# A change to a kernel

A Trainium2 kernel in raw Bass. Each change is traced through the code before it is run; then its result is given, and at the end why.

## The kernel

This version passes the check below. Parts that the changes do not touch are left out, as marked.

~~~python
from contextlib import ExitStack
import numpy as np
import concourse.bass as bass
from concourse import mybir
ALU = mybir.AluOpType
ACT = mybir.ActivationFunctionType
AX = mybir.AxisListType
F32 = mybir.dt.float32
F32R = mybir.dt.float32r
I32 = mybir.dt.int32
P = 128
def build_block(nc, S, x, x_t, w_in, b_in, Wo, bo, m_col_in, router_t, gate_up, down, shared_gate, shared_up,
                shared_down, out):
    _, NT, D = x.shape
    HEADS = 16
    HD = D // HEADS
    _, E, F2 = gate_up.shape
    F = F2 // 2
    SF = shared_gate.shape[1]
    T = NT * P
    Q = 4
    NQ = NT // Q
    QB = S // P // Q
    KC = SF // P
    NG = -(-(NT + E - 1) // Q)
    SLOTS = NG * Q
    QKV = 3 * D
    W = D + 1
    QRING = 2
    RING = 3
    EPS = 1e-5
    YRING = 4
    REG = T + P
    KEY0 = P - 1
    FAR = float(2 ** 18)
    FLOOR = 1e-24
    TINY = 1e-30
    APART = 1e-12
    assert D == P and F == P and QB == 2 and NG == 12 and KC == 4 and NQ == 8 and E * REG < FAR
    x_slots = nc.dram_tensor("x_slots", (E * REG, W), F32, kind="Internal").ap()
    y_slots = nc.dram_tensor("y_slots", (SLOTS * P, D), F32, kind="Internal").ap()
    with ExitStack() as ctx:
        def sb(name, shape, dt=F32):
            return ctx.enter_context(nc.sbuf_tensor(name, shape, dt))
        def sem(name):
            return ctx.enter_context(nc.semaphore(name))
        xres = sb("xres", [P, NT, D])
        h_rows = sb("h_rows", [P, NT, W])
        hT = sb("hT", [P, 2, T], F32R)
        hT_full = sb("hT_full", [P, T])
        st1 = sb("st1", [P, NT, 6])
        mv1 = sb("mv1", [P, NT, 2])
        rs1 = sb("rs1", [P, NT])
        nm2 = sb("nm2", [P, NT])
        st2 = sb("st2", [P, NT, 6])
        mv2 = sb("mv2", [P, NT, 2])
        rs2 = sb("rs2", [P, NT])
        w_o = sb("w_o", [P, D])
        ident = sb("ident", [P, P])
        before = sb("before", [P, P])
        ones = sb("ones", [P, P])
        eps_col = sb("eps_col", [P, 1])
        zero_col = sb("zero_col", [P, 1])
        slot_col = sb("slot_col", [P, 1])
        slot_row = sb("slot_row", [P, 1])
        floor_col = sb("floor_col", [P, 1])
        floor_neg = sb("floor_neg", [P, 1])
        rwT = sb("rwT", [P, E])
        sgT = sb("sgT", [P, 2, SF], F32R)
        suT = sb("suT", [P, 2, SF], F32R)
        sdT = sb("sdT", [P, KC * D])
        w_gu = sb("w_gu", [P, E, F2])
        w_dn = sb("w_dn", [P, E, D])
        sg_act = sb("sg_act", [P, 2, 512])
        s_act = sb("s_act", [P, 2, 512])
        far = sb("far", [P, Q, E])
        place_of = sb("place_of", [P, Q, E])
        near = sb("near", [P, Q])
        hot = sb("hot", [P, NQ, E, Q])
        from_slot = sb("from_slot", [P, NQ, Q])
        y_row = sb("y_row", [P, NT], I32)
        incl = sb("incl", [P, 2, E, Q])
        offs = sb("offs", [P, E, Q])
        rank = sb("rank", [P, Q])
        run_mask = sb("run_mask", [P, E, Q])
        seen = sb("seen", [P, NQ + 1, E])
        pos = sb("pos", [P, NT], I32)
        first_row = sb("first_row", [P, E])
        e_no = sb("e_no", [P, E])
        tot_i = sb("tot_i", [P, E], I32)
        til_i = sb("til_i", [P, E], I32)
        til = sb("til", [P, E])
        til_end = sb("til_end", [P, E])
        row_a = sb("row_a", [P, E])
        last_row = sb("last_row", [P, E])
        here_e = sb("here_e", [P, E])
        past = sb("past", [P, E])
        slot_e = sb("slot_e", [P, 1])
        slot_a = sb("slot_a", [P, 1])
        used = sb("used", [P, 1])
        slot_cols = sb("slot_cols", [P, 2])
        table = sb("table", [1, 2, SLOTS], I32)
        with ExitStack() as attention:
            def sb_a(name, shape, dt=F32):
                return attention.enter_context(nc.sbuf_tensor(name, shape, dt))
# ... lines 106 to 123 left out
            bo_two = sb_a("bo_two", [2, Q, D], F32R)
            two_col = sb_a("two_col", [2, 1])
            ones_r = sb_a("ones_r", [2, P], F32R)
        xg = sb("xg", [P, SLOTS, W])
        logit = sb("logit", [P, SLOTS])
        logit_silu = sb("logit_silu", [P, SLOTS])
        logit_inv = sb("logit_inv", [P, SLOTS])
        esc = sb("esc", [P, SLOTS])
        xgT = sb("xgT", [P, 2, Q * P])
        eg_act = sb("eg_act", [P, 2, Q, F])
        e_act = sb("e_act", [P, 2, Q, F])
        e_actT = sb("e_actT", [P, 2, Q * P])
        yg = sb("yg", [P, YRING, Q, D])
        offs_all = sb("offs_all", [P, NQ, E, Q])
        bank = [ctx.enter_context(nc.psum_tensor(f"bank{i}", [P, 512], F32)) for i in range(4)]
        pair = ctx.enter_context(nc.psum_tensor("quad_banks", [P, 4, 512], F32))
        ps_hT, ps_qy, ps_vk, ps_log = bank
        ps_gT, ps_aT, ps_yg = bank[3], bank[1], bank[2]
        Y_BANK = [bank[n] for n in (1, 0, 0, 1, 0, 1, 0, 1)]
        ld_x = [sem(f"ld_x{c}") for c in range(NQ)]
        ld_xt = [sem(f"ld_xt{c}") for c in range(NQ)]
        ld_wg, ld_wd, ld_m = sem("ld_wg"), sem("ld_wd"), sem("ld_m")
        ld_b, ld_bo, ld_wo, ld_wa = sem("ld_b"), sem("ld_bo"), sem("ld_wo"), sem("ld_wa")
        ld_rw, ld_sg, ld_su, ld_sd = sem("ld_rw"), sem("ld_sg"), sem("ld_su"), sem("ld_sd")
        k_col, k_id, k_pool, k_ids = sem("k_col"), sem("k_id"), sem("k_pool"), sem("k_ids")
        z_done, zero_st = sem("z_done"), sem("zero_st")
        dch = sem("dch")
        ach = sem("ach")
        m_step, mask_rdy = sem("m_step"), sem("mask_rdy")
        var1, std1, rstd1 = sem("var1"), sem("std1"), sem("rstd1")
        wc_mm, wc_rdy, bo_rdy = sem("wc_mm"), sem("wc_rdy"), sem("bo_rdy")
        hT_mm, hT_sb = sem("hT_mm"), sem("hT_sb")
        qkv_mm, qkv_sb, sq_done = sem("qkv_mm"), sem("qkv_sb"), sem("sq_done")
        ssum, floored, nrm, rn_rdy = sem("ssum"), sem("floored"), sem("nrm"), sem("rn_rdy")
        v_rdy, q_rdy = sem("v_rdy"), sem("q_rdy")
        vk_mm, vkm_rdy, wb_mm, wb_rdy = sem("vk_mm"), sem("vkm_rdy"), sem("wb_mm"), sem("wb_rdy")
        qT_mm, qT_sb, y_mm, x1_rdy = sem("qT_mm"), sem("qT_sb"), sem("y_mm"), sem("x1_rdy")
        var2, std2, rstd2, h_rdy = sem("var2"), sem("std2"), sem("rstd2"), sem("h_rdy")
        w_hi, w_lo, log_mm = sem("w_hi"), sem("w_lo"), sem("log_mm")
        hT_hi_rdy, hT_rdy = sem("hT_hi_rdy"), sem("hT_rdy")
        cnt_rdy, seen_rdy, base_mm, pos_rdy = sem("cnt_rdy"), sem("seen_rdy"), sem("base_mm"), sem("pos_rdy")
        tot_mm, cols_rdy, cols_mm, table_rdy = sem("tot_mm"), sem("cols_rdy"), sem("cols_mm"), sem("table_rdy")
        scat = [sem("scat0"), sem("scat1")]
        s_gu_mm, s_silu, s_act_rdy, s_dn_mm = sem("s_gu_mm"), sem("s_silu"), sem("s_act_rdy"), sem("s_dn_mm")
        y_free = sem("y_free")
        xg_ld = [sem(f"xg_ld{g}") for g in range(NG)]
        logit_rdy, logit_act, esc_rdy = sem("logit_rdy"), sem("logit_act"), sem("esc_rdy")
        gT_mm, gT_sb, e_gu_mm, e_silu, e_act_rdy = (
            sem("gT_mm"), sem("gT_sb"), sem("e_gu_mm"), sem("e_silu"), sem("e_act_rdy"))
        aT_mm, aT_sb, e_dn_mm, yg_rdy = sem("aT_mm"), sem("aT_sb"), sem("e_dn_mm"), sem("yg_rdy")
        y_st = [sem(f"y_st{i}") for i in range(YRING)]
        y_row_rdy = sem("y_row_rdy")
        back = [sem("back0"), sem("back1")]
        fin, out_st = sem("fin"), sem("out_st")
        block = ctx.enter_context(nc.Block())
        def tiles(c):
            return range(Q * c, Q * c + Q)
        table_cols = table[:].rearrange("o a n -> o (a n)")
        def gate_up_banks(par):
            return pair[:, 2 * par:2 * par + 2, :].rearrange("p a (b n) -> p (a b) n", b=2)
        def log_bank(c):
            return ps_vk if c in (5, 7) else ps_log
        def slot_values(which, g, engine, top):
            _, vals = nc.values_load_multi_w_load_instructions(
                table_cols[0:1, which * SLOTS + g * Q:which * SLOTS + g * Q + Q], engines=(engine,), min_val=0,
                max_val=top, skip_runtime_bounds_check_because="VectorE made them of counts and ranks in range")
            return vals
        @block.sync
        def _(sp):
            for c in range(NQ):
                sp.dma_start(xT[:, 512 * c:512 * c + 512], x_t[:, 512 * c:512 * c + 512]).then_inc(ld_xt[c], 16)
                sp.dma_start(xres[:, Q * c:Q * c + Q, :], x[:, Q * c:Q * c + Q, :]).then_inc(ld_x[c], 16)
                if c == 0:
                    sp.dma_start(b_qkv[:], b_in.partition_broadcast(P)).then_inc(ld_b, 16)
            sp.dma_start(w_sh[:, 0], shared_gate).then_inc(ld_sg, 16)
            sp.dma_start(w_sh[:, 1], shared_up).then_inc(ld_su, 16)
            sp.wait_ge(z_done, 1)
            heads_of = x_slots.rearrange("(e r) d -> r e d", e=E)
            sp.dma_start(heads_of[0:P], zeros[:]).then_inc(zero_st, 16)
            sp.dma_start(sdT[:], shared_down).then_inc(ld_sd, 16)
            sp.dma_start(w_gu[:], gate_up).then_inc(ld_wg, 16)
            sp.dma_start(w_dn[:], down).then_inc(ld_wd, 16)
            def load(g):
                first = slot_values(0, g, mybir.EngineType.SP, E * REG - P)
                if g == 0:
                    sp.wait_ge(zero_st, 16)
                    for landed in scat:
                        sp.wait_ge(landed, 16 * NT // 2)
                for j in range(Q):
                    sp.dma_start(xg[:, g * Q + j, :], x_slots[bass.ds(first[j], P), :]).then_inc(xg_ld[g], 16)
            def store(g):
                sp.wait_ge(yg_rdy, g + 1)
                sp.dma_start(y_slots[g * Q * P:(g + 1) * Q * P, :].rearrange("(j p) d -> p j d", p=P), yg[:, g % YRING]
                             ).then_inc(y_st[g % YRING], 16)
# ... lines 218 to 221 left out
                store(g)
            for c in range(0, NQ, 2):
                sp.wait_ge(fin, c + 1)
                sp.dma_start(out[:, Q * c:Q * c + Q, :], xres[:, Q * c:Q * c + Q, :]).then_inc(out_st, 16)
            sp.wait_ge(out_st, 16 * NQ)
        @block.gpsimd
        def _(pool):
            g = nc.gpsimd
            g.memset(zero_col[:], 0.0).then_inc(k_col, 1)
            g.memset(eps_col[:], EPS)
            g.memset(floor_col[:], FLOOR)
            g.memset(floor_neg[:], -FLOOR)
            g.memset(ident[:], 0.0)
            g.memset(before[:], 1.0)
            g.memset(ones[:], 1.0)
            g.memset(head_mask[:], 1.0)
            g.memset(two_col[:], 1.0)
            g.memset(run_mask[:], 1.0)
            g.memset(seen[:, 0], 0.0).then_inc(k_pool, 1)
            pool.wait_ge(k_pool, 1)
            g.affine_select(out=ident[:], in_=ident[:], compare_op=ALU.not_equal, fill=1.0, base=0,
                            pattern=[[-1, P]], channel_multiplier=1).then_inc(k_id, 1)
            g.affine_select(out=head_mask[:], in_=head_mask[:], compare_op=ALU.is_ge, fill=0.0, base=0,
                            pattern=[[-HD, HEADS], [0, HD]], channel_multiplier=1).then_inc(k_pool, 1)
            g.affine_select(out=before[:], in_=before[:], compare_op=ALU.is_gt, fill=0.0, base=0,
                            pattern=[[1, P]], channel_multiplier=-1)
            g.affine_select(out=two_col[:], in_=two_col[:], compare_op=ALU.is_gt, fill=0.0, base=0,
                            pattern=[[0, 1]], channel_multiplier=1)
            g.affine_select(out=run_mask[:], in_=run_mask[:], compare_op=ALU.not_equal, fill=0.0, base=0,
                            pattern=[[0, E], [1, Q]], channel_multiplier=0)
            pool.wait_ge(k_pool, 2)
            g.affine_select(out=head_mask[:], in_=head_mask[:], compare_op=ALU.is_ge, fill=0.0, base=HD - 1,
                            pattern=[[HD, HEADS], [0, HD]], channel_multiplier=-1).then_inc(k_pool, 1)
            g.iota(place_of[:], pattern=[[0, Q], [REG, E]], base=KEY0, channel_multiplier=0,
                   allow_small_or_imprecise_dtypes=True)
            g.iota(first_row[:], pattern=[[REG, E]], base=P, channel_multiplier=0,
                   allow_small_or_imprecise_dtypes=True)
            g.iota(e_no[:], pattern=[[1, E]], base=0, channel_multiplier=0, allow_small_or_imprecise_dtypes=True)
            g.iota(slot_col[:], pattern=[[0, 1]], base=0, channel_multiplier=1,
                   allow_small_or_imprecise_dtypes=True)
            g.iota(slot_row[:], pattern=[[0, 1]], base=0, channel_multiplier=P,
                   allow_small_or_imprecise_dtypes=True).then_inc(k_ids, 1)
            def scale_heads(c, col, r_col, done):
                pool.wait_ge(rn_rdy, c + 1)
                v = qkv[:, c % QRING, :, col:col + D].rearrange("p j (n d) -> p j n d", d=HD)
                r = rn[:, c % 2, :, r_col:r_col + HEADS].unsqueeze(3).broadcast_to([P, Q, HEADS, HD])
                g.tensor_tensor(v, v, r, ALU.mult).then_inc(done, 1)
            def scale_v(c):
                scale_heads(c, 2 * D, HEADS, v_rdy)
            def scale_q(c):
                scale_heads(c, 0, 0, q_rdy)
            def hT_lo(c):
                pool.wait_ge(hT_hi_rdy, c + 1)
                g.tensor_tensor(hT[:, 1, 512 * c:512 * c + 512], hT_full[:, 512 * c:512 * c + 512],
                                hT[:, 0, 512 * c:512 * c + 512].bitcast(F32), ALU.subtract).then_inc(hT_rdy, 1)
            def count(c):
                pool.wait_ge(cnt_rdy, c + 1)
                if c >= 1:
                    pool.wait_ge(seen_rdy, c)
                g.tensor_tensor(seen[:, c + 1], seen[:, c], incl[:, c % 2, :, Q - 1], ALU.add).then_inc(seen_rdy, 1)
            def scatter(t):
                if t % Q == 0:
                    pool.wait_ge(pos_rdy, t // Q + 1)
                if t >= 2:
                    pool.wait_ge(scat[t % 2], 16 * (t // 2))
                g.indirect_dma_start(out=x_slots, out_offset=bass.IndirectOffsetOnAxis(ap=pos[:, t:t + 1], axis=0),
                                     in_=h_rows[:, t, :], in_offset=None).then_inc(scat[t % 2], 16)
            scale_v(0)
# ... lines 290 to 354 left out
            pool.wait_ge(y_row_rdy, 1)
            for t in range(NT):
                if t >= 2:
                    pool.wait_ge(back[t % 2], 16 * (t // 2))
# ... lines 359 to 362 left out
        def _(act):
# ... lines 364 to 368 left out
            act.dma_start(rwT[:], router_t).then_inc(ld_rw, 16)
            act.wait_ge(ld_m, 16)
            act.wait_ge(k_col, 1)
            a.activation(m_tmp[:, 0:1], m_col[:], ACT.Exp, bias=zero_col[:], scale=-1.0).then_inc(ach, 1)
            act.wait_ge(m_step, 1)
            a.activation(m_tmp[:, 3:4], m_tmp[:, 2:3], ACT.Exp, bias=zero_col[:],
                         scale=-float(np.log(S))).then_inc(ach, 1)
            act.wait_ge(wc_mm, 1)
            a.copy(w_c[:], pair[:, 0, 0:QKV]).then_inc(wc_rdy, 1)
            act.wait_ge(k_id, 1)
            def std(dst, mv, var, done, c):
                t = slice(Q * c, Q * c + Q)
                act.wait_ge(var, c + 1)
                a.activation(dst[:, t], mv[:, t, 1], ACT.Sqrt, bias=eps_col[:], scale=1.0).then_inc(done, 1)
            def std_x(c):
                std(rs1, mv1, var1, std1, c)
            def std_h(c):
                std(rs2, mv2, var2, std2, c)
            def x1_copy(c):
                act.wait_ge(y_mm, c + 1)
                a.copy(xres[:, Q * c:Q * c + Q, :], ps_qy[:].rearrange("p (j d) -> p j d", d=D)).then_inc(x1_rdy, 1)
            def norm_h(c):
                act.wait_ge(rstd2, c + 1)
                act.wait_ge(x1_rdy, c + 1)
                for t in tiles(c):
                    last = a.activation(h_rows[:, t, 0:D], xres[:, t, :], ACT.Identity, bias=nm2[:, t:t + 1],
                                        scale=rs2[:, t:t + 1])
                last.then_inc(h_rdy, 1)
            def hT_copy(c):
                act.wait_ge(hT_mm, c + 1)
                a.copy(hT_full[:, 512 * c:512 * c + 512], ps_hT[:]).then_inc(hT_sb, 1)
            def hT_hi(c):
                act.wait_ge(hT_sb, c + 1)
                a.copy(hT[:, 0, 512 * c:512 * c + 512], hT_full[:, 512 * c:512 * c + 512]).then_inc(hT_hi_rdy, 1)
            def square(c):
                act.wait_ge(qkv_sb, 2 * (c + 1))
                if c >= 1:
                    act.wait_ge(ssum, c)
                a.activation(sq[:], qkv[:, c % QRING, :, 0:2 * D], ACT.Square).then_inc(sq_done, 1)
            def head_norms(c):
                act.wait_ge(ssum, c + 1)
                a.activation(ss[:, c % 2], ss[:, c % 2], ACT.Relu, bias=floor_neg[:], scale=1.0).then_inc(floored, 1)
                if c >= 2:
                    act.wait_ge(q_rdy, c - 1)
                act.wait_ge(floored, c + 1)
                a.activation(rn[:, c % 2], ss[:, c % 2], ACT.Sqrt, bias=floor_col[:], scale=1.0).then_inc(nrm, 1)
            def qT_copy(c):
                act.wait_ge(qT_mm, c + 1)
                if c >= RING:
                    act.wait_ge(y_mm, c - RING + 1)
                a.copy(qT[:, c % RING], ps_qy[:]).then_inc(qT_sb, 1)
            def wb_copy(b):
                act.wait_ge(wb_mm, b + 1)
                if b >= 2:
                    act.wait_ge(y_mm, QB * (b - 1))
                a.copy(wb[:, b % 2], ps_vk[:, D:2 * D]).then_inc(wb_rdy, 1)
            def weights_hi(n):
                act.wait_ge((ld_sg, ld_su)[n], 16)
                a.copy((sgT, suT)[n][:, 0], w_sh[:, n]).then_inc(w_hi, 1)
            def silu_shared(n):
                act.wait_ge(s_gu_mm, n + 1)
                a.activation(sg_act[:, n % 2], pair[:, 2 * (n % 2)], ACT.Silu).then_inc(s_silu, 1)
            def score_silu(g):
                act.wait_ge(logit_rdy, g + 1)
                here = slice(g * Q, g * Q + Q)
                a.activation(logit_silu[:, here], logit[:, here], ACT.Silu).then_inc(logit_act, 1)
            def rows_copy(g):
                act.wait_ge(gT_mm, g + 1)
                if g >= 2:
                    act.wait_ge(e_gu_mm, g - 1)
                a.copy(xgT[:, g % 2], ps_gT[:]).then_inc(gT_sb, 1)
            def gate(g):
                act.wait_ge(e_gu_mm, g + 1)
                if g >= 2:
                    act.wait_ge(e_act_rdy, g - 1)
                act.wait_ge(esc_rdy, g + 1)
                for j in range(Q):
                    last = a.activation(eg_act[:, g % 2, j], gate_up_banks(g % 2)[:, j, 0:F], ACT.Silu,
                                        scale=esc[:, g * Q + j:g * Q + j + 1])
                last.then_inc(e_silu, 1)
            def take_y(g):
                act.wait_ge(e_dn_mm, g + 1)
                if g >= YRING:
                    act.wait_ge(y_st[g % YRING], 16 * (g // YRING))
                a.copy(yg[:, g % YRING], ps_yg[:].rearrange("p (j d) -> p j d", d=D)).then_inc(yg_rdy, 1)
# ... lines 454 to 615 left out
        def _(dve):
            v = nc.vector
            links = [0]
            def link(ins):
                links[0] += 1
                ins.then_inc(dch, 1)
                dve.wait_ge(dch, links[0])
            def stats(c, st, mv, done):
                for t in tiles(c):
                    last = v.bn_stats(st[:, t, :], xres[:, t, :])
                link(last)
                for t in tiles(c):
                    last = v.bn_aggr(mv[:, t, :], st[:, t, :])
                last.then_inc(done, 1)
            def x_stats(c):
                dve.wait_ge(ld_x[c], 16)
                stats(c, st1, mv1, var1)
            def x_scales(c):
                t = slice(Q * c, Q * c + Q)
                dve.wait_ge(std1, c + 1)
                v.reciprocal(rs1[:, t], rs1[:, t]).then_inc(rstd1, 1)
            def x1_stats(c):
                dve.wait_ge(x1_rdy, c + 1)
                stats(c, st2, mv2, var2)
            def h_scales(c):
                t = slice(Q * c, Q * c + Q)
                dve.wait_ge(std2, c + 1)
                link(v.reciprocal(rs2[:, t], rs2[:, t]))
                v.scalar_tensor_tensor(out=nm2[:, t], in0=mv2[:, t, 0], scalar=-1.0, in1=rs2[:, t], op0=ALU.mult,
                                       op1=ALU.mult).then_inc(rstd2, 1)
            def take(c, h):
                if c == 0 and h == 0:
                    dve.wait_ge(ld_b, 16)
                if h == 0:
                    dve.wait_ge(rstd1, c + 1)
                    if c >= QRING:
                        dve.wait_ge(qT_mm, c - QRING + 1)
                        dve.wait_ge(vk_mm, c - QRING + 1)
                dve.wait_ge(qkv_mm, 2 * c + h + 1)
                for j in (2 * h, 2 * h + 1):
                    t = Q * c + j
                    last = v.scalar_tensor_tensor(out=qkv[:, c % QRING, j, :], in0=pair[:, j, 0:QKV],
                                                  scalar=rs1[:, t:t + 1], in1=b_qkv[:], op0=ALU.mult, op1=ALU.add)
                last.then_inc(qkv_sb, 1)
            def head_sums(c):
                dve.wait_ge(sq_done, c + 1)
                if c >= 2:
                    dve.wait_ge(nrm, c - 1)
                v.tensor_reduce(ss[:, c % 2], sq[:].rearrange("p j (n d) -> p j n d", d=HD), AX.X, ALU.add
                                ).then_inc(ssum, 1)
            def inv_norms(c):
                dve.wait_ge(nrm, c + 1)
                v.reciprocal(rn[:, c % 2], rn[:, c % 2]).then_inc(rn_rdy, 1)
            def mask_vk(b):
                if b == 0:
                    dve.wait_ge(mask_rdy, 1)
                dve.wait_ge(vk_mm, QB * (b + 1))
                if b >= 2:
                    dve.wait_ge(wb_mm, b - 1)
                v.tensor_tensor(vkm[:, b % 2], ps_vk[:, 0:D], head_mask[:], ALU.mult).then_inc(vkm_rdy, 1)
            def weights_lo(n):
                dve.wait_ge(w_hi, n + 1)
                w = (sgT, suT)[n]
                v.tensor_tensor(w[:, 1], w_sh[:, n], w[:, 0].bitcast(F32), ALU.subtract).then_inc(w_lo, 1)
            def choose(c):
                dve.wait_ge(log_mm, c + 1)
                logits = log_bank(c)[:, 0:Q * E].rearrange("p (t e) -> p t e", e=E)
                top = h_rows[:, Q * c:Q * c + Q, D]
                link(v.tensor_reduce(top, logits, AX.X, ALU.max))
                link(v.tensor_tensor(far[:], logits, top.unsqueeze(2).broadcast_to([P, Q, E]), ALU.is_lt))
                link(v.scalar_tensor_tensor(out=far[:], in0=far[:], scalar=FAR, in1=place_of[:], op0=ALU.mult,
                                            op1=ALU.add))
                link(v.tensor_reduce(near[:], far[:], AX.X, ALU.min))
                link(v.tensor_tensor(hot[:, c].rearrange("p e t -> p t e"), far[:],
                                     near[:].unsqueeze(2).broadcast_to([P, Q, E]), ALU.is_equal))
                if c >= 2:
                    dve.wait_ge(seen_rdy, c - 1)
                v.tensor_tensor_scan(incl[:, c % 2].rearrange("p e t -> p (e t)"),
                                     run_mask[:].rearrange("p e t -> p (e t)"),
                                     hot[:, c].rearrange("p e t -> p (e t)"), 0.0, ALU.mult, ALU.add).then_inc(cnt_rdy, 1)
            def place(c):
                dve.wait_ge(base_mm, c + 1)
                base = log_bank(c)[:, 128:128 + E]
                link(v.tensor_tensor(offs[:], incl[:, c % 2], base.unsqueeze(2).broadcast_to([P, E, Q]), ALU.add))
                link(v.tensor_tensor(offs[:], offs[:], hot[:, c], ALU.mult))
                link(v.tensor_reduce(rank[:], offs[:].rearrange("p e t -> p t e"), AX.X, ALU.add))
                v.tensor_tensor(pos[:, Q * c:Q * c + Q], rank[:], near[:], ALU.add).then_inc(pos_rdy, 1)
            def slot_rows():
                dve.wait_ge(tot_mm, 1)
                totals = ps_vk[:, 160:160 + E]
                link(v.tensor_scalar(tot_i[:], totals, float(P - 1), None, ALU.add))
                link(v.tensor_scalar(til_i[:], tot_i[:], P.bit_length() - 1, None, ALU.logical_shift_right))
                link(v.tensor_copy(til[:], til_i[:]))
                link(v.tensor_tensor_scan(til_end[:], ones[:, 0:E], til[:], 0.0, ALU.mult, ALU.add))
                link(v.scalar_tensor_tensor(out=last_row[:], in0=totals, scalar=0.0, in1=first_row[:], op0=ALU.add,
                                            op1=ALU.add))
                link(v.scalar_tensor_tensor(out=row_a[:], in0=til_end[:], scalar=float(-P), in1=last_row[:],
                                            op0=ALU.mult, op1=ALU.add))
                v.tensor_scalar(used[:], slot_col[:], til_end[:, E - 1:E], None, ALU.is_lt)
                link(v.tensor_scalar(past[:], til_end[:], slot_col[:], None, ALU.is_le))
                link(v.tensor_reduce(slot_e[:], past[:], AX.X, ALU.add))
                link(v.tensor_scalar(here_e[:], e_no[:], slot_e[:], None, ALU.is_equal))
                link(v.tensor_tensor(here_e[:], here_e[:], row_a[:], ALU.mult))
                link(v.tensor_reduce(slot_a[:], here_e[:], AX.X, ALU.add))
                v.tensor_scalar(slot_cols[:, 1:2], slot_e[:], float(E - 1), float(D), ALU.min, ALU.mult)
                v.scalar_tensor_tensor(out=slot_cols[:, 0:1], in0=slot_a[:], scalar=slot_row[:], in1=used[:],
                                       op0=ALU.add, op1=ALU.mult).then_inc(cols_rdy, 1)
            def take_table():
                dve.wait_ge(cols_mm, 1)
                v.tensor_copy(table[:].rearrange("o a n -> o (a n)"), ps_vk[0:1, 256:256 + 2 * SLOTS]
                              ).then_inc(table_rdy, 1)
            def y_rows():
                link(v.tensor_tensor(offs_all[:], hot[:], row_a[:].unsqueeze(1).unsqueeze(3).broadcast_to([P, NQ, E, Q]),
                                     ALU.mult))
                link(v.tensor_reduce(from_slot[:], offs_all[:].rearrange("p c e t -> p c t e"), AX.X, ALU.add))
                v.tensor_tensor(y_row[:], pos[:], from_slot[:].rearrange("p c t -> p (c t)"), ALU.subtract
                                ).then_inc(y_row_rdy, 1)
            def act_shared(n):
                dve.wait_ge(s_silu, n + 1)
                if n >= 2:
                    dve.wait_ge(s_dn_mm, n - 1)
                v.tensor_tensor(s_act[:, n % 2], pair[:, 2 * (n % 2) + 1], sg_act[:, n % 2], ALU.mult
                                ).then_inc(s_act_rdy, 1)
            def add_shared(c):
                dve.wait_ge(s_dn_mm, (c + 1) * KC)
                r = xres[:, Q * c:Q * c + Q, :]
                v.tensor_tensor(r, Y_BANK[c][:].rearrange("p (j d) -> p j d", d=D), r, ALU.add).then_inc(y_free, 1)
            def add_experts(c):
                for landed in back:
                    dve.wait_ge(landed, 16 * (Q // 2) * (c + 1))
                dve.wait_ge(y_free, c + 1)
                r = xres[:, Q * c:Q * c + Q, :]
                v.tensor_tensor(r, r, h_rows[:, Q * c:Q * c + Q, 0:D], ALU.add).then_inc(fin, 1)
            def score_logit(g):
                dve.wait_ge(xg_ld[g], 16 * Q)
                here = slice(g * Q, g * Q + Q)
                link(v.tensor_tensor(logit_inv[:, here], xg[:, here, D], xg[:, here, D], ALU.mult))
                link(v.tensor_scalar(logit_inv[:, here], logit_inv[:, here], TINY, APART, ALU.is_lt, ALU.mult))
                v.tensor_tensor(logit[:, here], logit_inv[:, here], xg[:, here, D], ALU.add).then_inc(logit_rdy, 1)
                dve.wait_ge(logit_rdy, g + 1)
                link(v.reciprocal(logit_inv[:, here], logit[:, here]))
            def score(g):
                dve.wait_ge(logit_act, g + 1)
                here = slice(g * Q, g * Q + Q)
                v.tensor_tensor(esc[:, here], logit_silu[:, here], logit_inv[:, here], ALU.mult).then_inc(esc_rdy, 1)
            def gated(g):
                dve.wait_ge(e_silu, g + 1)
                dve.wait_ge(esc_rdy, g + 1)
                if g >= 2:
                    dve.wait_ge(aT_mm, g - 1)
                for j in range(Q):
                    last = v.scalar_tensor_tensor(out=e_act[:, g % 2, j], in0=gate_up_banks(g % 2)[:, j, F:F2],
                                                  scalar=esc[:, g * Q + j:g * Q + j + 1], in1=eg_act[:, g % 2, j],
                                                  op0=ALU.mult, op1=ALU.mult)
                last.then_inc(e_act_rdy, 1)
            def turned_act(g):
                dve.wait_ge(aT_mm, g + 1)
                if g >= 2:
                    dve.wait_ge(e_dn_mm, g - 1)
                v.tensor_copy(e_actT[:, g % 2], ps_aT[:]).then_inc(aT_sb, 1)
            def scale_mask():
                dve.wait_ge(ach, 2)
                dve.wait_ge(k_pool, 3)
                v.tensor_scalar(head_mask[:], head_mask[:], m_tmp[:, 3:4], None, ALU.mult).then_inc(mask_rdy, 1)
            def bias_rows():
                dve.wait_ge(ld_bo, 16)
                dve.wait_ge(k_ids, 1)
                v.tensor_copy(ones_r[:], ones[0:2, :])
                link(v.tensor_copy(bo_top[:], bo_in[:]))
                link(v.tensor_scalar(bo_top[:].bitcast(F32), bo_top[:].bitcast(F32), two_col[:], None, ALU.mult))
                v.tensor_tensor(bo_two[:], bo_in[:].unsqueeze(1).broadcast_to([2, Q, D]),
                                bo_top[:].bitcast(F32).unsqueeze(1).broadcast_to([2, Q, D]), ALU.subtract
                                ).then_inc(bo_rdy, 1)
            v.memset(zeros[:], 0.0).then_inc(z_done, 1)
            dve.wait_ge(ach, 1)
            link(v.tensor_scalar(m_tmp[:, 1:2], m_tmp[:, 0:1], 1.0, None, ALU.add))
            v.reciprocal(m_tmp[:, 2:3], m_tmp[:, 1:2]).then_inc(m_step, 1)
            x_stats(0)
            x_stats(1)
            x_scales(0)
            x_stats(2)
            x_scales(1)
            take(0, 0)
            x_stats(3)
            take(0, 1)
            bias_rows()
            take(1, 0)
            x_stats(4)
            head_sums(0)
            take(1, 1)
            scale_mask()
            inv_norms(0)
            x_stats(5)
            head_sums(1)
            x_stats(6)
            inv_norms(1)
            x_stats(7)
            x_scales(2)
            x_scales(3)
            x_scales(4)
            x_scales(5)
            take(2, 0)
            mask_vk(0)
            take(2, 1)
# ... lines 820 to 980 left out
        def _(pe):
            te = nc.tensor
            def center_weights():
                pe.wait_ge(ld_wa, 16)
                te.matmul(pair[:, 0, 0:QKV], w_qkv[:, 0:D], w_qkv[:, D:D + QKV], start=True, stop=True
                          ).then_inc(wc_mm, 1)
            def free(after):
                if after:
                    pe.wait_ge(*after)
            def project(c, h, after=None):
                if c == 0 and h == 0:
                    pe.wait_ge(wc_rdy, 1)
                if h == 0:
                    pe.wait_ge(ld_xt[c], 16)
                free(after)
                for j in (2 * h, 2 * h + 1):
                    last = te.matmul(pair[:, j, 0:QKV], xT[:, P * (Q * c + j):P * (Q * c + j + 1)], w_c[:], start=True,
                                     stop=True)
                last.then_inc(qkv_mm, 1)
            def v_by_k(c, after=None):
                h = c % QB
                pe.wait_ge(v_rdy, c + 1)
                free(after)
                for j in range(Q):
                    last = te.matmul(ps_vk[:, 0:D], qkv[:, c % QRING, j, 2 * D:QKV], qkv[:, c % QRING, j, D:2 * D],
                                     start=(h == 0 and j == 0), stop=(h == QB - 1 and j == Q - 1))
                last.then_inc(vk_mm, 1)
            def fold_wo(b):
                if b == 0:
                    pe.wait_ge(ld_wo, 16)
                pe.wait_ge(vkm_rdy, b + 1)
                te.matmul(ps_vk[:, D:2 * D], vkm[:, b % 2], w_o[:], start=True, stop=True).then_inc(wb_mm, 1)
            def turn_q(c, after=None):
                if c == 0:
                    pe.wait_ge(k_id, 1)
                pe.wait_ge(q_rdy, c + 1)
                free(after)
                for j in range(Q):
                    last = te.transpose(ps_qy[:, P * j:P * j + P], qkv[:, c % QRING, j, 0:D], ident[:])
                last.then_inc(qT_mm, 1)
            def attend(c, after=None):
                if c == 0:
# ... lines 1023 to 1029 left out
                for j in range(Q):
                    last = te.matmul(ps_qy[:, P * j:P * j + P], qT[:, c % RING, P * j:P * j + P], wb[:, c // QB % 2],
                                     start=False, stop=(j == Q - 1))
                last.then_inc(y_mm, 1)
            def turn_h(c, after=None):
                pe.wait_ge(h_rdy, c + 1)
                free(after)
                for j, t in enumerate(tiles(c)):
                    last = te.transpose(ps_hT[:, P * j:P * j + P], h_rows[:, t, 0:D], ident[:])
                last.then_inc(hT_mm, 1)
            def route(c, after=None):
                if c == 0:
                    pe.wait_ge(ld_rw, 16)
                pe.wait_ge(hT_sb, c + 1)
                free(after)
                for j in range(Q):
                    last = te.matmul(log_bank(c)[:, E * j:E * j + E], hT_full[:, P * (Q * c + j):P * (Q * c + j + 1)],
                                     rwT[:], start=True, stop=True)
                last.then_inc(log_mm, 1)
            def count_before(c):
                pe.wait_ge(cnt_rdy, c + 1)
                to = log_bank(c)[:, 128:128 + E]
                mine = incl[:, c % 2, :, Q - 1]
                if c == 0:
                    te.matmul(to, before[:], mine, start=True, stop=True).then_inc(base_mm, 1)
                else:
                    te.matmul(to, before[:], mine, start=True, stop=False)
                    pe.wait_ge(seen_rdy, c)
                    te.matmul(to, ones[:], seen[:, c], start=False, stop=True).then_inc(base_mm, 1)
            def count_all(after):
                pe.wait_ge(seen_rdy, NQ)
                free(after)
                te.matmul(ps_vk[:, 160:160 + E], ones[:], seen[:, NQ], start=True, stop=True).then_inc(tot_mm, 1)
            def turn_table():
                pe.wait_ge(cols_rdy, 1)
                te.matmul(ps_vk[0:1, 256:256 + SLOTS], slot_cols[:, 0:1], ident[:, 0:SLOTS], start=True, stop=True)
                te.matmul(ps_vk[0:1, 256 + SLOTS:256 + 2 * SLOTS], slot_cols[:, 1:2], ident[:, 0:SLOTS], start=True,
                          stop=True).then_inc(cols_mm, 1)
            def split_product(to, lhs, rhs):
                te.matmul(to, lhs[:, 0], rhs[:, 0], start=True, stop=False)
                te.matmul(to, lhs[:, 0], rhs[:, 1], start=False, stop=False)
                return te.matmul(to, lhs[:, 1], rhs[:, 0], start=False, stop=True)
            def gate_up_shared(n, after=None):
                c, k = divmod(n, KC)
                if n == 0:
                    pe.wait_ge(w_lo, 2)
                pe.wait_ge(hT_rdy, c + 1)
                free(after)
                h = hT[:, :, 512 * c:512 * c + 512]
                split_product(pair[:, 2 * (k % 2)], sgT[:, :, P * k:P * k + P], h)
                split_product(pair[:, 2 * (k % 2) + 1], suT[:, :, P * k:P * k + P], h).then_inc(s_gu_mm, 1)
            def down_shared(n, after=None):
                c, k = divmod(n, KC)
                if n == 0:
                    pe.wait_ge(ld_sd, 16)
                pe.wait_ge(s_act_rdy, n + 1)
                free(after)
                for j in range(Q):
                    here = slice(P * j, P * j + P)
                    last = te.matmul(Y_BANK[c][:, here], s_act[:, n % 2, here], sdT[:, D * k:D * k + D],
                                     start=(k == 0 and j == 0), stop=(k == KC - 1 and j == Q - 1))
                last.then_inc(s_dn_mm, 1)
            gu_cols = w_gu[:].rearrange("p e c -> p (e c)")
            dn_cols = w_dn[:].rearrange("p e c -> p (e c)")
            held = {}
            def turn_rows(g, after=None):
                pe.wait_ge(xg_ld[g], 16 * Q)
                free(after)
                for j in range(Q):
                    mm = te.transpose(ps_gT[:, P * j:P * j + P], xg[:, g * Q + j, 0:D], ident[:])
                mm.then_inc(gT_mm, 1)
            def gate_up_experts(g, after=None):
                if g == 0:
                    pe.wait_ge(table_rdy, 1)
                    pe.wait_ge(ld_wg, 16)
                held[g] = slot_values(1, g, mybir.EngineType.PE, (E - 1) * D)
                pe.wait_ge(gT_sb, g + 1)
                free(after)
                for j in range(Q):
                    mm = te.matmul(gate_up_banks(g % 2)[:, j, :], xgT[:, g % 2, P * j:P * j + P],
                                   gu_cols[:, bass.ds(held[g][j] * 2, F2)], start=True, stop=True)
                mm.then_inc(e_gu_mm, 1)
            def turn_act(g, after=None):
                pe.wait_ge(e_act_rdy, g + 1)
                free(after)
                for j in range(Q):
                    mm = te.transpose(ps_aT[:, P * j:P * j + P], e_act[:, g % 2, j, :], ident[:])
                mm.then_inc(aT_mm, 1)
            def down_experts(g, after=None):
                if g == 0:
                    pe.wait_ge(ld_wd, 16)
                pe.wait_ge(aT_sb, g + 1)
                free(after)
                cols = held.pop(g)
                for j in range(Q):
                    here = slice(P * j, P * j + P)
                    mm = te.matmul(ps_yg[:, here], e_actT[:, g % 2, here], dn_cols[:, bass.ds(cols[j], D)], start=True,
                                   stop=True)
                mm.then_inc(e_dn_mm, 1)
# ... lines 1129 to 1158 left out
            project(6, 0, after=(qkv_sb, 11))
            route(1, after=(pos_rdy, 1))
            project(6, 1, after=(qkv_sb, 12))
            attend(3, after=(x1_rdy, 3))
# ... lines 1163 to 1167 left out
            turn_q(5, after=(qT_sb, 5))
            route(2, after=(pos_rdy, 2))
            fold_wo(2)
            project(7, 0, after=(qkv_sb, 13))
# ... lines 1172 to 1175 left out
            attend(5, after=(x1_rdy, 5))
            route(3, after=(pos_rdy, 3))
            gate_up_shared(0, after=(qkv_sb, 15))
            gate_up_shared(1, after=(qkv_sb, 16))
            turn_h(4, after=(hT_sb, 4))
            count_before(3)
            v_by_k(6, after=(wb_rdy, 3))
            route(4, after=(pos_rdy, 4))
            turn_q(6, after=(x1_rdy, 6))
            gate_up_shared(2, after=(s_act_rdy, 1))
# ... lines 1186 to 1195 left out
            turn_h(6, after=(hT_sb, 6))
            route(6, after=(pos_rdy, 5))
            turn_h(7, after=(hT_sb, 7))
            count_before(6)
            down_shared(0, after=(x1_rdy, 8))
            route(7, after=(pos_rdy, 6))
            gate_up_shared(4, after=(s_act_rdy, 3))
            count_before(7)
            down_shared(1)
            down_shared(2)
            count_all(after=(pos_rdy, 8))
            gate_up_shared(5, after=(s_act_rdy, 4))
            down_shared(3)
            gate_up_shared(6, after=(s_act_rdy, 5))
            turn_table()
            down_shared(4, after=(hT_sb, 8))
            gate_up_shared(7, after=(s_act_rdy, 6))
            down_shared(5)
            down_shared(6)
            gate_up_shared(8, after=(s_act_rdy, 7))
            down_shared(7)
            gate_up_shared(9, after=(s_act_rdy, 8))
            turn_rows(0, after=(pos_rdy, 7))
            gate_up_shared(10, after=(s_act_rdy, 9))
            down_shared(8, after=(y_free, 2))
            turn_rows(1, after=(gT_sb, 1))
            down_shared(9)
            gate_up_experts(0, after=(s_act_rdy, 11))
            turn_rows(2, after=(gT_sb, 2))
            gate_up_experts(1, after=(s_act_rdy, 10))
            turn_rows(3, after=(gT_sb, 3))
            down_shared(10)
            gate_up_experts(2, after=(e_act_rdy, 1))
            turn_act(0, after=(y_free, 1))
            gate_up_experts(3, after=(e_act_rdy, 2))
            turn_act(1, after=(aT_sb, 1))
            down_experts(0, after=(table_rdy, 1))
            turn_rows(4, after=(gT_sb, 4))
            turn_act(2, after=(aT_sb, 2))
            down_experts(1, after=(yg_rdy, 1))
            turn_rows(5, after=(gT_sb, 5))
            turn_act(3, after=(aT_sb, 3))
            gate_up_experts(4, after=(e_act_rdy, 3))
            turn_rows(6, after=(gT_sb, 6))
            gate_up_experts(5, after=(e_act_rdy, 4))
            turn_rows(7, after=(gT_sb, 7))
            down_experts(2, after=(yg_rdy, 2))
            turn_act(4, after=(aT_sb, 4))
            gate_up_experts(6, after=(e_act_rdy, 5))
            turn_rows(8, after=(gT_sb, 8))
            gate_up_experts(7, after=(e_act_rdy, 6))
            turn_act(5, after=(aT_sb, 5))
# ... lines 1248 to 1250 left out
            down_experts(4, after=(yg_rdy, 4))
            turn_rows(9, after=(gT_sb, 9))
            gate_up_shared(11, after=(e_act_rdy, 8))
            down_experts(5, after=(yg_rdy, 5))
            turn_rows(10, after=(gT_sb, 10))
            turn_act(7, after=(aT_sb, 7))
            gate_up_experts(9, after=(s_act_rdy, 12))
            turn_rows(11, after=(gT_sb, 11))
            turn_act(8, after=(aT_sb, 8))
            gate_up_experts(10, after=(e_act_rdy, 9))
# ... lines 1261 to 1311 left out
_INS = ["L0_attn_x", "x_t", "w_in", "b_in", "L0_attn_Wo", "L0_attn_bo", "m_of_column", "router_t", "gate_up", "down",
        "shared_gate", "shared_up", "shared_down"]
def _laid_out(inputs):
    a = {name: np.asarray(value) for name, value in inputs.items()}
    B, S, D = a["L0_attn_x"].shape
# ... lines 1317 to 1323 left out
    heads = a["L0_attn_m"].shape[0]
    a["m_of_column"] = np.broadcast_to(a["L0_attn_m"].reshape(heads, 1), (heads, D // heads)).reshape(D, 1)
    a["router_t"] = a["L0_ffn_router_w"].T
    a["gate_up"] = a["L0_ffn_gate_up_proj"].transpose(1, 0, 2)
# ... lines 1328 to 1330 left out
    a["shared_down"] = a["L0_ffn_shared_down_w"].T.reshape(-1, P, D).transpose(1, 0, 2).reshape(P, -1)
    return {name: np.ascontiguousarray(a[name]) for name in _INS}
def kernel(**inputs):
    import concourse.bacc as bacc
    from concourse.bass_utils import run_bass_kernel_spmd
    nc = bacc.Bacc("TRN2", target_bir_lowering=False, num_devices=1)
    B, S, D = inputs["L0_attn_x"].shape
    arrays = _laid_out(inputs)
    args = [nc.dram_tensor(name, a.shape, F32, kind="ExternalInput").ap() for name, a in arrays.items()]
    out = nc.dram_tensor("out", arrays["L0_attn_x"].shape, F32, kind="ExternalOutput").ap()
    build_block(nc, S, *args, out)
    laid = run_bass_kernel_spmd(nc, [arrays], core_ids=[0]).results[0]["out"]
    return np.ascontiguousarray(np.asarray(laid).transpose(1, 0, 2)).reshape(B, S, D)
~~~

## The check

Each version is built for the chip and then run in the instruction-level simulator with its race detector on. The run must end, and the outputs must be finite and agree with the reference within bounds. A version can fail by a data race, a semaphore race, a deadlock, NaN or inf, wrong values, a read of memory that it has not written, or a refusal by the build. The simulator fills memory that was never written with NaN and refuses most reads of bytes that still belong to an earlier tile. The race detector takes semaphore waits and drains, with what follows from them, as order. Queue order serves between TensorE's matmuls and transposes, except in the row-tile case below; on another engine it does not order a compute instruction's write after an earlier compute instruction's read, whatever the distance. It also counts as data races, when nothing orders them, two engines on one PSUM bank and 32-partition quadrant, reads included; two matmuls from different row tiles of one tiling mode into one bank and quadrant; and two Pool instructions in which different Q7 cores both read or both write the same 16 partitions, the cores being counted from each operand's start partition. A wait on an engine's compute instruction covers its earlier compute instructions. Most reads of SBUF or PSUM bytes last written under another tensor's name are refused, padding included.

## Change 1, to the kernel above

~~~diff
--- before.py
+++ after.py
@@ -73,15 +73,12 @@
         w_dn = sb("w_dn", [P, E, D])
         sg_act = sb("sg_act", [P, 2, 512])
         s_act = sb("s_act", [P, 2, 512])
-        far = sb("far", [P, Q, E])
         place_of = sb("place_of", [P, Q, E])
         near = sb("near", [P, Q])
         hot = sb("hot", [P, NQ, E, Q])
         from_slot = sb("from_slot", [P, NQ, Q])
         y_row = sb("y_row", [P, NT], I32)
         incl = sb("incl", [P, 2, E, Q])
-        offs = sb("offs", [P, E, Q])
-        rank = sb("rank", [P, Q])
         run_mask = sb("run_mask", [P, E, Q])
         seen = sb("seen", [P, NQ + 1, E])
         pos = sb("pos", [P, NT], I32)
@@ -183,6 +180,12 @@
             return pair[:, 2 * par:2 * par + 2, :].rearrange("p a (b n) -> p (a b) n", b=2)
         def log_bank(c):
             return ps_vk if c in (5, 7) else ps_log
+        def far_of(c):
+            return log_bank(c)[:, 192:192 + Q * E].rearrange("p (t e) -> p t e", e=E)
+        def offs_of(c):
+            return log_bank(c)[:, 256:256 + Q * E].rearrange("p (e t) -> p e t", t=Q)
+        def rank_of(c):
+            return log_bank(c)[:, 320:320 + Q]
         def slot_values(which, g, engine, top):
             _, vals = nc.values_load_multi_w_load_instructions(
                 table_cols[0:1, which * SLOTS + g * Q:which * SLOTS + g * Q + Q], engines=(engine,), min_val=0,
@@ -641,8 +644,9 @@
                 t = slice(Q * c, Q * c + Q)
                 dve.wait_ge(std2, c + 1)
                 link(v.reciprocal(rs2[:, t], rs2[:, t]))
-                v.scalar_tensor_tensor(out=nm2[:, t], in0=mv2[:, t, 0], scalar=-1.0, in1=rs2[:, t], op0=ALU.mult,
-                                       op1=ALU.mult).then_inc(rstd2, 1)
+                for n in tiles(c):
+                    last = v.tensor_scalar(nm2[:, n:n + 1], mv2[:, n, 0:1], rs2[:, n:n + 1], -1.0, ALU.mult, ALU.mult)
+                last.then_inc(rstd2, 1)
             def take(c, h):
                 if c == 0 and h == 0:
                     dve.wait_ge(ld_b, 16)
@@ -681,12 +685,13 @@
                 dve.wait_ge(log_mm, c + 1)
                 logits = log_bank(c)[:, 0:Q * E].rearrange("p (t e) -> p t e", e=E)
                 top = h_rows[:, Q * c:Q * c + Q, D]
+                far = far_of(c)
                 link(v.tensor_reduce(top, logits, AX.X, ALU.max))
-                link(v.tensor_tensor(far[:], logits, top.unsqueeze(2).broadcast_to([P, Q, E]), ALU.is_lt))
-                link(v.scalar_tensor_tensor(out=far[:], in0=far[:], scalar=FAR, in1=place_of[:], op0=ALU.mult,
+                link(v.tensor_tensor(far, logits, top.unsqueeze(2).broadcast_to([P, Q, E]), ALU.is_lt))
+                link(v.scalar_tensor_tensor(out=far, in0=far, scalar=FAR, in1=place_of[:], op0=ALU.mult,
                                             op1=ALU.add))
-                link(v.tensor_reduce(near[:], far[:], AX.X, ALU.min))
-                link(v.tensor_tensor(hot[:, c].rearrange("p e t -> p t e"), far[:],
+                link(v.tensor_reduce(near[:], far, AX.X, ALU.min))
+                link(v.tensor_tensor(hot[:, c].rearrange("p e t -> p t e"), far,
                                      near[:].unsqueeze(2).broadcast_to([P, Q, E]), ALU.is_equal))
                 if c >= 2:
                     dve.wait_ge(seen_rdy, c - 1)
@@ -696,10 +701,11 @@
             def place(c):
                 dve.wait_ge(base_mm, c + 1)
                 base = log_bank(c)[:, 128:128 + E]
-                link(v.tensor_tensor(offs[:], incl[:, c % 2], base.unsqueeze(2).broadcast_to([P, E, Q]), ALU.add))
-                link(v.tensor_tensor(offs[:], offs[:], hot[:, c], ALU.mult))
-                link(v.tensor_reduce(rank[:], offs[:].rearrange("p e t -> p t e"), AX.X, ALU.add))
-                v.tensor_tensor(pos[:, Q * c:Q * c + Q], rank[:], near[:], ALU.add).then_inc(pos_rdy, 1)
+                offs, rank = offs_of(c), rank_of(c)
+                link(v.tensor_tensor(offs, incl[:, c % 2], base.unsqueeze(2).broadcast_to([P, E, Q]), ALU.add))
+                link(v.tensor_tensor(offs, offs, hot[:, c], ALU.mult))
+                link(v.tensor_reduce(rank, offs.rearrange("p e t -> p t e"), AX.X, ALU.add))
+                v.tensor_tensor(pos[:, Q * c:Q * c + Q], rank, near[:], ALU.add).then_inc(pos_rdy, 1)
             def slot_rows():
                 dve.wait_ge(tot_mm, 1)
                 totals = ps_vk[:, 160:160 + E]
~~~

### Trace

1. Hunks, in order.
 - Allocations: SBUF tensors `far`, `offs` and `rank` disappear.
 - New helpers: `far_of(c)` is columns 192 to 192+Q*E of `log_bank(c)`, `offs_of(c)` is columns 256 to 256+Q*E, and `rank_of(c)` is 320:324. The bank is `ps_vk` (bank[2]) for c = 5 and 7, otherwise `ps_log` (bank[3], also `ps_gT`).
 - `h_scales`: one `scalar_tensor_tensor` into `nm2[:, t]` becomes four `tensor_scalar` instructions; the last increments `rstd2`.
 - `choose`: `far` is in PSUM; five links as before.
 - `place`: `offs` and `rank` are in PSUM; three links and one `pos_rdy` as before.

2. Column ranges. NG is asserted to be 12 with Q = 4, and NQ = 8 gives NT = 32, so 32+E-1 lies in 45..48 and E in 14..17. With E = 16, Q*E = 64: logits 0:64, base 128:144, totals 160:176, far 192:256, offs 256:320, rank 320:324, all inside 512 columns. With E = 17, far would reach 260 and touch offs, but far's last read is the linked `hot` instruction, before `place` writes offs. At any E in that range nothing live is overlapped inside one c. Closed.

3. `h_scales`. `v.tensor_scalar(nm2[:, n:n + 1], mv2[:, n, 0:1], rs2[:, n:n + 1], -1.0, ALU.mult, ALU.mult)`: the input is [P,1], the first scalar is a [P,1] pointer in fp32, the second an immediate. The product is mean * rstd * -1, as before. Is `rs2` stale, being a just-written pointer scalar? The Trainium skill warns that a statistic used as the next Vector op's scalar is read stale without a semaphore; here `link(v.reciprocal(...))` waits on `dch` first. `mv2` was written before `var2`, which ACT's `std` waits on before `std2`, and `dve.wait_ge(std2, c + 1)` follows. For c = 0 the columns are 0..3, for c = 7 they are 28..31. `norm_h` waits `rstd2 >= c + 1`, incremented once per c by the fourth instruction, and a wait on it covers the other three. The four write disjoint columns.

4. Operand legality in PSUM. The Trainium skill states that a Vector instruction takes at most one tensor input from PSUM, the second being read as zeros. Counted per instruction:
 - max: logits only, output in `h_rows`.
 - is_lt: logits in PSUM, `top` in SBUF.
 - stt: `far` in PSUM, `place_of` in SBUF.
 - min: `far` only, output `near` in SBUF.
 - is_equal: `far` in PSUM, `near` in SBUF.
 - add: `incl` in SBUF, `base` in PSUM.
 - mult: `offs` in PSUM, `hot` in SBUF.
 - reduce: `offs` only, output `rank`.
 - pos: `rank` in PSUM, `near` in SBUF.

 No instruction has two. Every PSUM output is F32, so 4-byte words are written. Pool reads only `incl`, `seen`, `pos` and `h_rows` here, none of it in PSUM. Legal throughout.

5. First write before first read. `far` is written by is_lt before stt reads it, `offs` by the add, `rank` by the reduce, each followed by `link`. All are views of the same tensor, `ps_log` or `ps_vk`, so no foreign name appears. The in-place stt and mult have identical input and output patterns. Values: at most 2^18 + 15*4224 + 127, exact in fp32.

6. Can a matmul reach the bank while DVE works on `far`? In `choose(0)`, DVE starts after `log_mm >= 1`. The next printed write to ps_log by PE is `count_before(0)`, behind `pe.wait_ge(cnt_rdy, c + 1)`. `cnt_rdy` is incremented by the scan, which comes after the linked `hot` instruction, the last PSUM access of `choose`. `count_before(3)` and `count_before(6)` need 4 and 7 in the same way. The extra far accesses all precede the increment. Ordered.

7. Can a matmul reach the bank while DVE works on `offs` and `rank`? `place(c)` starts after `base_mm >= c + 1`. The final instruction reading `rank` increments `pos_rdy`. Formerly only the first instruction of `place` touched PSUM, so the question is whether any later PE write waits on something earlier than `pos_rdy`.
 - ps_log: `route(1, after=(pos_rdy, 1))`, `route(2, after=(pos_rdy, 2))`, `route(3, ... 3)`, `route(4, ... 4)`. Then `route(6, after=(pos_rdy, 5))`, where 5 means place(4), the last ps_log user. Then `turn_rows(0, after=(pos_rdy, 7))`, where 7 means place(6).
 - ps_vk: `route(7, after=(pos_rdy, 6))`, meaning place(5) is done. `count_all(after=(pos_rdy, 8))`, meaning place(7) is done. `turn_table` waits `cols_rdy`, later still; `down_experts(0, ...)` follows `table_rdy`.

 While place(5) uses ps_vk, route(6) writes ps_log: different banks. Every printed wait covers the new last access.

8. The entry of c = 5 into ps_vk, where far at 192:256 lies in the `ps_vk[:, D:2 * D]` columns of `fold_wo` and `wb_copy`. Lines 1186 to 1195, holding `route(5)`, are left out. The printed functions still bound it: `route(5)` overwrites the columns `mask_vk(3)` reads. A `fold_wo(3)` or `wb_copy(3)` overlapping choose(5)'s existing logit reads would be a bank conflict already, since collisions go by bank and quadrant rather than columns. Nothing increments a semaphore other than `dch` inside `choose` before `cnt_rdy`, so a PE or ACT wait that ordered the old reads also orders the new ones. No printed line contradicts this.

9. DVE against itself. `rank` of c is read by the unlinked `pos` instruction, then rewritten by the next `place` on the same bank. For c = 0 the path is `pos_rdy` 1, route(1), `log_mm` 2, choose(1). For 4 to 6 it is `pos_rdy` 5, route(6), `log_mm` 7. For 5 to 7 it is `pos_rdy` 6, route(7), `log_mm` 8. `near` stays in SBUF, and the next choose's first link covers earlier instructions. No write follows a read on queue order alone.

10. Accumulation bits. `count_before(c)` uses start=True, then start=False for c >= 1, with DVE idle in that bank between. Vector writes neither set nor clear the bits, and base columns 128:144 are touched by no new write. `count_before`'s start clears bits across the bank, not data; far is dead by then. The next `route` uses start=True on its own columns. Totals at 160:176 and the table at 256:352 are likewise written with start=True after place(7). The sums are unchanged.

11. ACT and the banks. `wb_copy` reads ps_vk earlier, by step 8. `rows_copy` reads ps_gT after `gT_mm`, behind `pos_rdy >= 7`. `take_y` comes after `e_dn_mm`, behind `table_rdy`. None meets the new accesses.

12. Space and names. The removed SBUF tensors hold 528 bytes a partition, and the attention overlay shifts as a whole. Printed code has no remaining use of the removed names outside `choose` and `place`, where locals replace them.

13. Weighing. No fault was found. The riskiest new access is the `rank` read in the last instruction of `place`, now in PSUM; it is closed by that instruction's `.then_inc(pos_rdy, 1)` and the `route`, `turn_rows` and `count_all` waits on it. The remaining doubt is the unseen placement of `route(5)`. A pass is forecast.

Verdict before the run: it passes the check (chance of passing: 88 in 100).

### Result

The version passed the check. It also gave the right result on a Trainium2 chip.

## Why change 1 passed

A near version failed with a data race:

~~~text
PsumBankConflict: PSUM bank conflict (core 0): PE WRITE(bank3) and the earlier DVE WRITE(bank3) both use PSUM bank 3, partitions 0-31, and nothing orders them: the earlier instruction is DVE instruction #138 and engine PE is only synchronized with DVE instructions through #135.
Prior Instruction I-1530 : DVE Reciprocal out=[dt.float32@bank3_set+484:[[512, 128], [1, 4]]] in=[dt.float32@std2_of_set+4:[[32, 128], [1, 4]]]  update:S[dch]++1
[cut]
~~~

From that version to this one (the hunks that bear on the fault; 10 others are left out):

~~~diff
--- before.py
+++ after.py
@@ -137,5 +136,4 @@
         pair = ctx.enter_context(nc.psum_tensor("quad_banks", [P, 4, 512], F32))
         ps_hT, ps_qy, ps_vk, ps_log = bank
-        bank_far = bank[3][:, 192:512]
         ps_gT, ps_aT, ps_yg = bank[3], bank[1], bank[2]
         Y_BANK = [bank[n] for n in (1, 0, 0, 1, 0, 1, 0, 1)]
@@ -183,9 +181,10 @@
         def log_bank(c):
             return ps_vk if c in (5, 7) else ps_log
-        far = bank_far[:, 0:Q * E].rearrange("p (t e) -> p t e", e=E)
-        run_mask = bank_far[:, 2 * Q * E:3 * Q * E]
-        offs = bank_far[:, 3 * Q * E:4 * Q * E].rearrange("p (e t) -> p e t", t=Q)
-        rank = bank_far[:, 256:256 + Q]
-        rs2_near = bank_far[:, 288:288 + NT]
+        def far_of(c):
+            return log_bank(c)[:, 192:192 + Q * E].rearrange("p (t e) -> p t e", e=E)
+        def offs_of(c):
+            return log_bank(c)[:, 256:256 + Q * E].rearrange("p (e t) -> p e t", t=Q)
+        def rank_of(c):
+            return log_bank(c)[:, 320:320 + Q]
         def slot_values(which, g, engine, top):
             _, vals = nc.values_load_multi_w_load_instructions(
@@ -645,8 +644,8 @@
                 t = slice(Q * c, Q * c + Q)
                 dve.wait_ge(std2, c + 1)
-                v.reciprocal(rs2[:, t], std2_of[:, t])
-                link(v.reciprocal(rs2_near[:, t], std2_of[:, t]))
-                v.scalar_tensor_tensor(out=nm2[:, t], in0=mv2[:, t, 0], scalar=-1.0, in1=rs2_near[:, t], op0=ALU.mult,
-                                       op1=ALU.mult).then_inc(rstd2, 1)
+                link(v.reciprocal(rs2[:, t], rs2[:, t]))
+                for n in tiles(c):
+                    last = v.tensor_scalar(nm2[:, n:n + 1], mv2[:, n, 0:1], rs2[:, n:n + 1], -1.0, ALU.mult, ALU.mult)
+                last.then_inc(rstd2, 1)
             def take(c, h):
                 if c == 0 and h == 0:
~~~

The easy place to break was bank 3, `ps_log`, which PE also writes. `h_scales` takes no part in the `log_mm` to `pos_rdy` handshake, so scratch used there for one c can lack an order against one of the bank's PE matmuls for an earlier c.

The near version's message shows this. Its `Reciprocal` writes `bank3_set+484`, and 192 + 288 + 4 = 484, so the instruction is `rs2_near[:, t]` for c = 1. PE was synchronized with DVE only through #135, and the write is #138. The PE instruction is not named; it is likely a `ps_log` matmul, such as that of `count_before(0)`.

Here `link(v.reciprocal(rs2[:, t], rs2[:, t]))` and the four `tensor_scalar` instructions stay in SBUF. The scratch left in PSUM lies inside `choose` and `place`. `choose` starts after `log_mm` and finishes its PSUM accesses before the scan's `.then_inc(cnt_rdy, 1)`, on which `count_before` waits. `place` starts after `base_mm` and ends in `.then_inc(pos_rdy, 1)`, on which the printed `route` and `turn_rows(0, after=(pos_rdy, 7))` calls wait. `far_of(c)` follows `log_bank(c)`, so c = 5 and 7 stay off bank 3.

The deciding rule, from the check and the message: two engines on one PSUM bank and quadrant need an order, whatever the columns.

The trace in hindsight. The forecast was right. Steps 6 and 7 decided it; step 3 traced `h_scales` through `rs2` without remarking that staying out of PSUM was the point.

Step 2 is false in "At any E in that range nothing live is overlapped inside one c": at E = 17, offs is 256:324 and covers rank's 320:324 while the reduce reads it. E is not printed; at 16 or below the two are disjoint.

Step 6 is false in "The next printed write to ps_log by PE is `count_before(0)`": that call is not printed, and the first printed call writing `ps_log` is `route(1, after=(pos_rdy, 1))`.

Step 8 rested on the left-out `route(5)`. The pass settles that doubt for the check, and the separate chip result was right too.

To carry over. When Vector scratch moves into a PSUM bank that PE also writes, check for each instruction touching it that a wait on PE comes before it and that PE's next write there waits on it, and keep out scratch of functions, such as `h_scales`, that run outside that handshake.
